# First hand-synchronised DLRM tower: table gathers, pairwise dot products, feature concatenation and a three-layer MLP across five engines

A Trainium2 kernel in raw Bass, reviewed for correctness before it was run.

## The reference

~~~python
import numpy as np
import jax
import jax.numpy as jnp
def _softmax(x, axis=-1):
    return jax.nn.softmax(x, axis=axis)
def _gelu(x):
    return jax.nn.gelu(x, approximate=True)
def _silu(x):
    return jax.nn.silu(x)
def _sigmoid(x):
    return jax.nn.sigmoid(x)
def _layernorm(x, axis=-1, eps=1e-05):
    m = jnp.mean(x, axis=axis, keepdims=True)
    v = jnp.var(x, axis=axis, keepdims=True)
    return (x - m) / jnp.sqrt(v + eps)
def _scatter_add(tgt, idx, src, axis=0):
    return tgt.at[idx].add(src)
def _segment_sum(src, seg, n):
    return jax.ops.segment_sum(src, seg, n)
kernel_name = 'mk_dlrm_tower_d1_rec_r8_3ec779'
def setup_inputs(seed: int=0):
    np.random.seed(seed)
    _w = jnp.asarray
    def _rec_inputs():
        import jax
        import jax.numpy as jnp
        _tk = jax.random.key(seed)
        dense_ctx = jax.random.normal(jax.random.fold_in(_tk, 190), (512, 16), jnp.float32)
        ids = jnp.stack([jax.random.randint(jax.random.fold_in(_tk, 200 + f), (512,), 0, v, jnp.int32) for f, v in enumerate([12500, 1250, 12500, 1000, 125000, 1250, 1000, 1000, 1000, 1000, 1250, 12500, 12500, 12500, 1250, 12500, 12500, 1250, 1000, 1000, 1250, 1250, 12500, 1250, 1250, 1000, 1000, 1250, 1250, 1000, 1000, 1250])], axis=1)
        tbl_0 = 0.05 * jax.random.normal(jax.random.fold_in(_tk, 500 + 0), (12500, 128), jnp.float32)
        tbl_1 = 0.05 * jax.random.normal(jax.random.fold_in(_tk, 500 + 1), (1250, 128), jnp.float32)
        tbl_2 = 0.05 * jax.random.normal(jax.random.fold_in(_tk, 500 + 2), (12500, 128), jnp.float32)
        tbl_3 = 0.05 * jax.random.normal(jax.random.fold_in(_tk, 500 + 3), (1000, 128), jnp.float32)
        tbl_4 = 0.05 * jax.random.normal(jax.random.fold_in(_tk, 500 + 4), (125000, 128), jnp.float32)
        tbl_5 = 0.05 * jax.random.normal(jax.random.fold_in(_tk, 500 + 5), (1250, 128), jnp.float32)
        tbl_6 = 0.05 * jax.random.normal(jax.random.fold_in(_tk, 500 + 6), (1000, 128), jnp.float32)
        tbl_7 = 0.05 * jax.random.normal(jax.random.fold_in(_tk, 500 + 7), (1000, 128), jnp.float32)
        tbl_8 = 0.05 * jax.random.normal(jax.random.fold_in(_tk, 500 + 8), (1000, 128), jnp.float32)
        tbl_9 = 0.05 * jax.random.normal(jax.random.fold_in(_tk, 500 + 9), (1000, 128), jnp.float32)
        tbl_10 = 0.05 * jax.random.normal(jax.random.fold_in(_tk, 500 + 10), (1250, 128), jnp.float32)
        tbl_11 = 0.05 * jax.random.normal(jax.random.fold_in(_tk, 500 + 11), (12500, 128), jnp.float32)
        tbl_12 = 0.05 * jax.random.normal(jax.random.fold_in(_tk, 500 + 12), (12500, 128), jnp.float32)
        tbl_13 = 0.05 * jax.random.normal(jax.random.fold_in(_tk, 500 + 13), (12500, 128), jnp.float32)
        tbl_14 = 0.05 * jax.random.normal(jax.random.fold_in(_tk, 500 + 14), (1250, 128), jnp.float32)
        tbl_15 = 0.05 * jax.random.normal(jax.random.fold_in(_tk, 500 + 15), (12500, 128), jnp.float32)
        tbl_16 = 0.05 * jax.random.normal(jax.random.fold_in(_tk, 500 + 16), (12500, 128), jnp.float32)
        tbl_17 = 0.05 * jax.random.normal(jax.random.fold_in(_tk, 500 + 17), (1250, 128), jnp.float32)
        tbl_18 = 0.05 * jax.random.normal(jax.random.fold_in(_tk, 500 + 18), (1000, 128), jnp.float32)
        tbl_19 = 0.05 * jax.random.normal(jax.random.fold_in(_tk, 500 + 19), (1000, 128), jnp.float32)
        tbl_20 = 0.05 * jax.random.normal(jax.random.fold_in(_tk, 500 + 20), (1250, 128), jnp.float32)
        tbl_21 = 0.05 * jax.random.normal(jax.random.fold_in(_tk, 500 + 21), (1250, 128), jnp.float32)
        tbl_22 = 0.05 * jax.random.normal(jax.random.fold_in(_tk, 500 + 22), (12500, 128), jnp.float32)
        tbl_23 = 0.05 * jax.random.normal(jax.random.fold_in(_tk, 500 + 23), (1250, 128), jnp.float32)
        tbl_24 = 0.05 * jax.random.normal(jax.random.fold_in(_tk, 500 + 24), (1250, 128), jnp.float32)
        tbl_25 = 0.05 * jax.random.normal(jax.random.fold_in(_tk, 500 + 25), (1000, 128), jnp.float32)
        tbl_26 = 0.05 * jax.random.normal(jax.random.fold_in(_tk, 500 + 26), (1000, 128), jnp.float32)
        tbl_27 = 0.05 * jax.random.normal(jax.random.fold_in(_tk, 500 + 27), (1250, 128), jnp.float32)
        tbl_28 = 0.05 * jax.random.normal(jax.random.fold_in(_tk, 500 + 28), (1250, 128), jnp.float32)
        tbl_29 = 0.05 * jax.random.normal(jax.random.fold_in(_tk, 500 + 29), (1000, 128), jnp.float32)
        tbl_30 = 0.05 * jax.random.normal(jax.random.fold_in(_tk, 500 + 30), (1000, 128), jnp.float32)
        tbl_31 = 0.05 * jax.random.normal(jax.random.fold_in(_tk, 500 + 31), (1250, 128), jnp.float32)
        _rk = jax.random.fold_in(_tk, 7)
        W_top1 = 0.0441942 * jax.random.normal(jax.random.fold_in(_tk, 801), (512, 512), jnp.float32)
        W_top2 = 0.0441942 * jax.random.normal(jax.random.fold_in(_tk, 802), (512, 256), jnp.float32)
        W_top3 = 0.0625 * jax.random.normal(jax.random.fold_in(_tk, 803), (256, 1), jnp.float32)
        b_top1 = jnp.zeros((512,), jnp.float32)
        b_top2 = jnp.zeros((256,), jnp.float32)
        return (dense_ctx, ids, tbl_0, tbl_1, tbl_2, tbl_3, tbl_4, tbl_5, tbl_6, tbl_7, tbl_8, tbl_9, tbl_10, tbl_11, tbl_12, tbl_13, tbl_14, tbl_15, tbl_16, tbl_17, tbl_18, tbl_19, tbl_20, tbl_21, tbl_22, tbl_23, tbl_24, tbl_25, tbl_26, tbl_27, tbl_28, tbl_29, tbl_30, tbl_31, W_top1, b_top1, W_top2, b_top2, W_top3)
    dense_ctx, ids, tbl_0, tbl_1, tbl_2, tbl_3, tbl_4, tbl_5, tbl_6, tbl_7, tbl_8, tbl_9, tbl_10, tbl_11, tbl_12, tbl_13, tbl_14, tbl_15, tbl_16, tbl_17, tbl_18, tbl_19, tbl_20, tbl_21, tbl_22, tbl_23, tbl_24, tbl_25, tbl_26, tbl_27, tbl_28, tbl_29, tbl_30, tbl_31, W_top1, b_top1, W_top2, b_top2, W_top3 = _rec_inputs()
    def _L0_rec_setup():
        import jax, jax.numpy as jnp
        import numpy as np
        B, F, D = (2048, 32, 128)
        key = jax.random.key(seed)
        inputs = jax.random.normal(key, (B, F, D), dtype=jnp.float32)
        return {'inputs': inputs}
    _L0_rec_all = _L0_rec_setup()
    _L0_rec_in = {k: v for k, v in _L0_rec_all.items() if k in ()}
    del _L0_rec_all
    return {'dense_ctx': dense_ctx, 'ids': ids, 'tbl_0': tbl_0, 'tbl_1': tbl_1, 'tbl_2': tbl_2, 'tbl_3': tbl_3, 'tbl_4': tbl_4, 'tbl_5': tbl_5, 'tbl_6': tbl_6, 'tbl_7': tbl_7, 'tbl_8': tbl_8, 'tbl_9': tbl_9, 'tbl_10': tbl_10, 'tbl_11': tbl_11, 'tbl_12': tbl_12, 'tbl_13': tbl_13, 'tbl_14': tbl_14, 'tbl_15': tbl_15, 'tbl_16': tbl_16, 'tbl_17': tbl_17, 'tbl_18': tbl_18, 'tbl_19': tbl_19, 'tbl_20': tbl_20, 'tbl_21': tbl_21, 'tbl_22': tbl_22, 'tbl_23': tbl_23, 'tbl_24': tbl_24, 'tbl_25': tbl_25, 'tbl_26': tbl_26, 'tbl_27': tbl_27, 'tbl_28': tbl_28, 'tbl_29': tbl_29, 'tbl_30': tbl_30, 'tbl_31': tbl_31, 'W_top1': W_top1, 'b_top1': b_top1, 'W_top2': W_top2, 'b_top2': b_top2, 'W_top3': W_top3}
def reference(dense_ctx, ids, tbl_0, tbl_1, tbl_2, tbl_3, tbl_4, tbl_5, tbl_6, tbl_7, tbl_8, tbl_9, tbl_10, tbl_11, tbl_12, tbl_13, tbl_14, tbl_15, tbl_16, tbl_17, tbl_18, tbl_19, tbl_20, tbl_21, tbl_22, tbl_23, tbl_24, tbl_25, tbl_26, tbl_27, tbl_28, tbl_29, tbl_30, tbl_31, W_top1, b_top1, W_top2, b_top2, W_top3):
    import jax
    import jax.numpy as jnp
    def _L0_rec_ref(inputs):
        import jax, jax.numpy as jnp
        import numpy as np
        B, F, D = (2048, 32, 128)
        dot_products = jnp.einsum('bfd,bgd->bfg', inputs, inputs)
        num_feas = inputs.shape[1]
        iu, ju = jnp.triu_indices(num_feas, k=1)
        return dot_products[:, iu, ju]
    e = jnp.stack([tbl_0[ids[:, 0]], tbl_1[ids[:, 1]], tbl_2[ids[:, 2]], tbl_3[ids[:, 3]], tbl_4[ids[:, 4]], tbl_5[ids[:, 5]], tbl_6[ids[:, 6]], tbl_7[ids[:, 7]], tbl_8[ids[:, 8]], tbl_9[ids[:, 9]], tbl_10[ids[:, 10]], tbl_11[ids[:, 11]], tbl_12[ids[:, 12]], tbl_13[ids[:, 13]], tbl_14[ids[:, 14]], tbl_15[ids[:, 15]], tbl_16[ids[:, 16]], tbl_17[ids[:, 17]], tbl_18[ids[:, 18]], tbl_19[ids[:, 19]], tbl_20[ids[:, 20]], tbl_21[ids[:, 21]], tbl_22[ids[:, 22]], tbl_23[ids[:, 23]], tbl_24[ids[:, 24]], tbl_25[ids[:, 25]], tbl_26[ids[:, 26]], tbl_27[ids[:, 27]], tbl_28[ids[:, 28]], tbl_29[ids[:, 29]], tbl_30[ids[:, 30]], tbl_31[ids[:, 31]]], axis=1)
    z = _L0_rec_ref(e)
    z = z.reshape(z.shape[0], -1)
    h = jnp.concatenate([z, dense_ctx], axis=1)
    h = jnp.maximum(h @ W_top1 + b_top1, 0.0)
    h = jnp.maximum(h @ W_top2 + b_top2, 0.0)
    y = h @ W_top3
    return y
_drawn_inputs = setup_inputs
def setup_inputs(seed=0):
    import zlib
    import numpy as np
    out = dict(_drawn_inputs(seed))
    spreads = {'b_top1': (0.0, 0.1), 'b_top2': (0.0, 0.1)}
    factors = {}
    for name, (base, spread) in spreads.items():
        noise = np.random.default_rng([zlib.crc32(name.encode()), seed]).standard_normal(out[name].shape)
        drawn = base * np.exp(spread * noise) if base else spread * noise
        out[name] = jnp.asarray(drawn.astype(out[name].dtype))
    for name, factor in factors.items():
        out[name] = (out[name] * factor).astype(out[name].dtype)
    return out
~~~

## The kernel

A first version; none has passed the check yet.

The kernel processes 512 samples in four batches of 128. It gathers 32 embedding rows per sample, transposes them on the TensorEngine and packs four samples into each 128x128 Gram matmul, so the diagonal 32x32 blocks hold every pairwise dot product. Those blocks are scattered into `zT` in a padded feature order, and `w1s` is zeroed and loaded in the same order, so no triangular extraction is needed. The dense features take the free slot, three matmul layers follow, and counting semaphores with two-deep buffers let the engines overlap.

~~~python
import concourse.bass as bass
from concourse import mybir
from contextlib import ExitStack
BATCH = 512
TABLES = 32
DIM = 128
DENSE = 16
P = 128
TILES = BATCH // P
QUADRANTS = 4
CHUNKS = TABLES // QUADRANTS
HID1, HID2 = 512, 256
H1B, H2B = HID1 // P, HID2 // P
TGROUP = 4
TGROUPS = TABLES // TGROUP
QUADS = P // QUADRANTS
GQ = 8
GROUNDS = QUADS // GQ
def dlrm_tower(nc, dense, ids, tables, w1, b1, w2, b2, w3, y):
    fp32 = mybir.dt.float32
    i32 = mybir.dt.int32
    ACT = mybir.ActivationFunctionType
    ALU = mybir.AluOpType
    ctx = ExitStack()
    with ctx:
        def sb(name, shape, dt=fp32):
            return ctx.enter_context(nc.sbuf_tensor(name, shape, dt))
        def pb(name, shape):
            return ctx.enter_context(nc.psum_tensor(name, shape, fp32))
        def sem(name):
            return ctx.enter_context(nc.semaphore(name))
        idx = sb("idx", [P, TILES, TABLES], i32)
        emb = sb("emb", [P, TILES, TABLES, DIM])
        embT = sb("embT", [P, 2, P, TABLES])
        ident = sb("ident", [P, P])
        den = sb("den", [P, TILES, DENSE])
        w1s = sb("w1s", [P, CHUNKS, HID1])
        w2s = sb("w2s", [P, H1B, HID2])
        w3s = sb("w3s", [P, H2B])
        b1s = sb("b1s", [P, H1B])
        b2s = sb("b2s", [P, H2B])
        zT = sb("zT", [P, 2, CHUNKS, P])
        h1 = sb("h1", [P, 2, H1B, P])
        h2 = sb("h2", [P, 2, H2B, P])
        ys = sb("ys", [1, BATCH])
        tp = [pb(f"tp{i}", [P, TGROUP, P]) for i in range(2)]
        gram = [pb(f"gram{i}", [P, GQ, P]) for i in range(2)]
        ps1 = pb("ps1", [P, H1B, P])
        ps2 = pb("ps2", [P, 4, P])
        idx_in = sem("idx_in")
        gathered = [[sem(f"gathered_{t}_{g}") for g in range(TGROUPS)] for t in range(TILES)]
        ident_zero = sem("ident_zero")
        ident_ready = sem("ident_ready")
        w1_zero = sem("w1_zero")
        w1_in = sem("w1_in")
        w_in = sem("w_in")
        den_in = sem("den_in")
        z_zero = sem("z_zero")
        tp_full = sem("tp_full")
        tp_even_out = sem("tp_even_out")
        tp_odd_out = sem("tp_odd_out")
        denT_full = sem("denT_full")
        denT_out = sem("denT_out")
        gram_full = sem("gram_full")
        gram_dve_out = sem("gram_dve_out")
        gram_act_out = sem("gram_act_out")
        l1_full = sem("l1_full")
        l1_out = sem("l1_out")
        l2_full = sem("l2_full")
        l2_out = sem("l2_out")
        l3_full = sem("l3_full")
        l3_out = sem("l3_out")
        y_out = sem("y_out")
        block = ctx.enter_context(nc.Block())
        @block.sync
        def _(sp):
            sp.dma_start(idx[:, :, :], ids.rearrange("(t p) f -> p t f", p=P)).then_inc(idx_in, 16)
            sp.dma_start(den[:, :, :], dense.rearrange("(t p) f -> p t f", p=P)).then_inc(den_in, 16)
            sp.wait_ge(w1_zero, 1)
            row = 0
            for f in range(TABLES - 1):
                j, c = f // CHUNKS, f % CHUNKS
                n = TABLES - 1 - f
                sp.dma_start(w1s[32 * j + f + 1:32 * j + TABLES, c, :], w1[row:row + n, :]).then_inc(w1_in, 16)
                row += n
            sp.dma_start(w1s[96:96 + DENSE, CHUNKS - 1, :], w1[row:row + DENSE, :]).then_inc(w1_in, 16)
            sp.dma_start(w2s[:, :, :], w2.rearrange("(k p) n -> p k n", p=P)).then_inc(w_in, 16)
            with nc.allow_non_contiguous_dma(reason="short vectors"):
                sp.dma_start(w3s[:, :], w3.rearrange("(k p) o -> p (k o)", p=P)).then_inc(w_in, 16)
                sp.dma_start(b1s[:, :], b1.rearrange("(k p) -> p k", p=P)).then_inc(w_in, 16)
                sp.dma_start(b2s[:, :], b2.rearrange("(k p) -> p k", p=P)).then_inc(w_in, 16)
            sp.wait_ge(l3_out, TILES)
            sp.dma_start(y.rearrange("b o -> o b"), ys[:, :]).then_inc(y_out, 16)
            sp.wait_ge(y_out, 16)
        @block.gpsimd
        def _(pool):
            pool.memset(ident[:, :], 0.0).then_inc(ident_zero, 1)
            pool.wait_ge(ident_zero, 1)
            pool.affine_select(out=ident[:, :], in_=ident[:, :], compare_op=ALU.not_equal, fill=1.0,
                               base=0, pattern=[[-1, P]], channel_multiplier=1).then_inc(ident_ready, 1)
            pool.wait_ge(idx_in, 16)
            for t in range(TILES):
                for f in range(TABLES):
                    pool.indirect_dma_start(emb[:, t, f, :], None, tables[f][:, :],
                                            bass.IndirectOffsetOnAxis(idx[:, t, f:f + 1], 0)
                                            ).then_inc(gathered[t][f // TGROUP], 16)
        def tp_copy(engine, copy, t, g):
            engine.wait_ge(tp_full, t * TGROUPS + g + 1)
            if t >= 2:
                engine.wait_ge(gram_full, GROUNDS * (t - 1))
            return copy(embT[:, t % 2, :, TGROUP * g:TGROUP * (g + 1)],
                        tp[g % 2][:, :, :].rearrange("p f b -> p b f"))
        def gram_copy(engine, copy, t, r, quadrants, done):
            n = t * GROUNDS + r
            engine.wait_ge(gram_full, n + 1)
            if t >= 2:
                engine.wait_ge(l1_full, t - 1)
            src = gram[n % 2]
            dst = zT[:, t % 2, :, :].rearrange("p c (q s) -> p s q c", s=QUADRANTS)
            for s in quadrants:
                for j in range(QUADRANTS):
                    m = CHUNKS if j < QUADRANTS - 1 else CHUNKS - 1
                    c0 = 32 * s + CHUNKS * j
                    last = copy(dst[32 * j:32 * j + 32, s, GQ * r:GQ * (r + 1), 0:m],
                                src[32 * s:32 * s + 32, :, c0:c0 + m])
            last.then_inc(done, 1)
        @block.vector
        def _(dve):
            nc.vector.memset(w1s[:, :, :], 0.0).then_inc(w1_zero, 1)
            nc.vector.memset(zT[96:128, :, CHUNKS - 1, :], 0.0).then_inc(z_zero, 1)
            for t in range(TILES):
                for g in range(0, TGROUPS, 2):
                    tp_copy(dve, nc.vector.tensor_copy, t, g).then_inc(tp_even_out, 1)
                dve.wait_ge(denT_full, t + 1)
                if t == 0:
                    dve.wait_ge(z_zero, 1)
                if t >= 2:
                    dve.wait_ge(l1_full, t - 1)
                nc.vector.tensor_copy(zT[96:96 + DENSE, t % 2, CHUNKS - 1, :], ps2[0:DENSE, 3, :]).then_inc(denT_out, 1)
                for r in range(GROUNDS):
                    gram_copy(dve, nc.vector.tensor_copy, t, r, (0, 1), gram_dve_out)
                if t == 0:
                    dve.wait_ge(w_in, 64)
                for hb in range(H1B):
                    dve.wait_ge(l1_full, t + 1)
                    last = nc.vector.tensor_scalar(h1[:, t % 2, hb, :], ps1[:, hb, :], b1s[:, hb:hb + 1], 0.0,
                                                   ALU.add, ALU.max)
                last.then_inc(l1_out, 1)
                dve.wait_ge(l2_full, t + 1)
                for ob in range(H2B):
                    last = nc.vector.tensor_scalar(h2[:, t % 2, ob, :], ps2[:, ob, :], b2s[:, ob:ob + 1], 0.0,
                                                   ALU.add, ALU.max)
                last.then_inc(l2_out, 1)
                dve.wait_ge(l3_full, t + 1)
                nc.vector.tensor_copy(ys[0:1, t * P:(t + 1) * P], ps2[0:1, 2, :]).then_inc(l3_out, 1)
        @block.scalar
        def _(act):
            for t in range(TILES):
                for g in range(1, TGROUPS, 2):
                    tp_copy(act, nc.scalar.copy, t, g).then_inc(tp_odd_out, 1)
                for r in range(GROUNDS):
                    gram_copy(act, nc.scalar.copy, t, r, (2, 3), gram_act_out)
        @block.tensor
        def _(pe):
            pe.wait_ge(ident_ready, 1)
            for t in range(TILES):
                for g in range(TGROUPS):
                    pe.wait_ge(gathered[t][g], 16 * TGROUP)
                    k = t * TGROUPS // 2 + g // 2
                    if k >= 1:
                        pe.wait_ge((tp_even_out, tp_odd_out)[g % 2], k)
                    for i in range(TGROUP):
                        last = nc.tensor.transpose(tp[g % 2][:, i, :], emb[:, t, TGROUP * g + i, :], ident[:, :])
                    last.then_inc(tp_full, 1)
                if t == 0:
                    pe.wait_ge(den_in, 16)
                if t >= 1:
                    pe.wait_ge(l3_out, t)
                nc.tensor.transpose(ps2[0:DENSE, 3, :], den[:, t, :], ident[:, :]).then_inc(denT_full, 1)
                pe.wait_ge(tp_even_out, (t + 1) * TGROUPS // 2)
                pe.wait_ge(tp_odd_out, (t + 1) * TGROUPS // 2)
                for r in range(GROUNDS):
                    n = t * GROUNDS + r
                    if n >= 2:
                        pe.wait_ge(gram_dve_out, n - 1)
                        pe.wait_ge(gram_act_out, n - 1)
                    for i in range(GQ):
                        q = GQ * r + i
                        quad = embT[:, t % 2, QUADRANTS * q:QUADRANTS * (q + 1), :].rearrange("p s f -> p (s f)")
                        last = nc.tensor.matmul(gram[n % 2][:, i, :], quad, quad, start=True, stop=True)
                    last.then_inc(gram_full, 1)
                if t == 0:
                    pe.wait_ge(w1_in, 16 * TABLES)
                    pe.wait_ge(w_in, 64)
                pe.wait_ge(denT_out, t + 1)
                pe.wait_ge(gram_dve_out, (t + 1) * GROUNDS)
                pe.wait_ge(gram_act_out, (t + 1) * GROUNDS)
                if t >= 1:
                    pe.wait_ge(l1_out, t)
                for hb in range(H1B):
                    for c in range(CHUNKS):
                        last = nc.tensor.matmul(ps1[:, hb, :], w1s[:, c, hb * P:(hb + 1) * P], zT[:, t % 2, c, :],
                                                start=(c == 0), stop=(c == CHUNKS - 1))
                last.then_inc(l1_full, 1)
                pe.wait_ge(l1_out, t + 1)
                for ob in range(H2B):
                    for hb in range(H1B):
                        last = nc.tensor.matmul(ps2[:, ob, :], w2s[:, hb, ob * P:(ob + 1) * P], h1[:, t % 2, hb, :],
                                                start=(hb == 0), stop=(hb == H1B - 1))
                last.then_inc(l2_full, 1)
                pe.wait_ge(l2_out, t + 1)
                for ob in range(H2B):
                    last = nc.tensor.matmul(ps2[0:1, 2, :], w3s[:, ob:ob + 1], h2[:, t % 2, ob, :],
                                            start=(ob == 0), stop=(ob == H2B - 1))
                last.then_inc(l3_full, 1)
_INS = (['dense_ctx', 'ids'] + [f'tbl_{f}' for f in range(TABLES)]
        + ['W_top1', 'b_top1', 'W_top2', 'b_top2', 'W_top3'])
def kernel(**inputs):
    import numpy as _np
    import concourse.bacc as _bacc
    from concourse import mybir as _mybir
    from concourse.bass_utils import run_bass_kernel_spmd as _run
    nc = _bacc.Bacc("TRN2", target_bir_lowering=False, num_devices=1)
    arrays, args = {}, {}
    for name in _INS:
        a = _np.ascontiguousarray(inputs[name])
        arrays[f"in_{name}"] = a
        args[name] = nc.dram_tensor(f"in_{name}", a.shape, _mybir.dt.from_np(a.dtype), kind="ExternalInput").ap()
    y = nc.dram_tensor("out_y", (BATCH, 1), _mybir.dt.float32, kind="ExternalOutput").ap()
    dlrm_tower(nc, args['dense_ctx'], args['ids'], [args[f'tbl_{f}'] for f in range(TABLES)],
               args['W_top1'], args['b_top1'], args['W_top2'], args['b_top2'], args['W_top3'], y)
    r = _run(nc, [arrays], core_ids=[0])
    return r.results[0]["out_y"]
~~~

## The check

The check is the build for the chip, then a run in the instruction-level simulator with its race detector on. The run must end, and the outputs must be finite and agree with the reference within bounds. The ways it can end:

A. it passes
B. a data race: two accesses to the same memory (SBUF, PSUM or DRAM) that nothing orders, a PSUM bank conflict among them
C. a semaphore race: a wait that different increments can meet, or an increment or clear that is not ordered with a wait and can change what the wait sees
D. deadlock or hang: instructions wait on each other for ever, whether the build finds the cycle, the simulator stops, or the run times out
E. NaN or inf turns up in an output or on the way
F. wrong values: finite, but they differ from the reference by more than the check allows
G. a read of memory that was never written or still holds another tile's data, or an access out of bounds
H. the build refuses the kernel: no space, an operand or instruction that the hardware rules do not allow, or a check of the builder such as low-precision accumulation
I. the chip stops the program with an error

## The review, before the run

**Feature layout.** `gram_copy` puts G[f', 8j+c] at `zT` partition 32j+f', chunk c. The weight loop sends the n = 31-f rows of feature f to `w1s[32 * j + f + 1:32 * j + TABLES, c, :]` with j = f//8 and c = f%8. Partition 32j+f' then holds pair (f, f') in `triu_indices` order.
- Rows sum to 496, and dense rows 496..511 land at partitions 96..111 of chunk 7.
- For j = 3, m = 7, so the Gram copies never touch that slot.
- Entries with f' <= f meet zero weights. `zT[112:128]` of chunk 7 is zeroed in both halves, so no unwritten bytes reach the matmul.
- Column 4q+s is the local batch index in `embT`, `zT` and `ys`.

**Gather and transposes.** Four DMAs of 16 meet `pe.wait_ge(gathered[t][g], 16 * TGROUP)`, the full total. Use k of a `tp` buffer waits for k evacuations on its own parity. DVE reads only `tp[0]` and ACT only `tp[1]`, so they use separate banks.

**`embT`.** DVE writes even groups and ACT odd ones, at disjoint addresses. Reuse at t >= 2 waits `gram_full >= 4(t-1)`, which is the last Gram round of t-2. PE waits for 4(t+1) on both output counters before the Gram matmuls.

**`gram`.** Round n overwrites round n-2 after both drain counters reach n-1. Each counter rises once per round, on the last of eight in-order copies. The [P, 8, 128] tile spans two banks, and each 512-byte matmul output stays inside one.

**Least trusted place.** DVE and ACT read the same `gram` bank with no order between them: `(0, 1), gram_dve_out` against `(2, 3), gram_act_out`. DVE touches PSUM partitions 0-63 and ACT 64-127. The Trainium skill's PSUM page says collisions are per bank and 32-partition quadrant, and that different quadrants of one bank run clean. This is safe unless the detector works on whole banks. Their `zT` writes interleave by s at 4-byte granularity but never share an element.

**`ps2`.** Four uses share this bank.
- The dense transpose waits `l3_out >= t`, which follows every earlier DVE read.
- Layer 2 runs after `denT_out >= t+1`, and layer 3 after `l2_out >= t+1`.
- Each start flag comes when no other group is open. It clears written-bits and leaves data, so `ps2[:, 0, :]` survives the start for ob = 1.

**`ps1`, `h1`, `h2`, `zT`.** `ps1` reuse waits `l1_out >= t`. `h1` and `h2` reuse follows from the earlier `l2_full` and `l3_full` waits. `zT` reuse waits `l1_full >= t-1`, which is the layer-1 read of t-2. The memset overlap with the dense copy is closed by `z_zero`.

**Weights.** The memset of `w1s` precedes its DMAs through `w1_zero`. There are 31 + 1 = 32 DMAs, or 512, which matches `16 * TABLES`. Four DMAs give `w_in` 64. No wait sits at a partial DMA count.

**Deadlock.** SP issues `idx` and `den` before it waits on DVE's first memset. At t >= 1, PE's `l3_out` wait needs only DVE work whose inputs PE has already posted. ACT depends only on `tp_full`, `gram_full` and `l1_full`. SP's wait of 4 on `l3_out` matches four increments.

**Space and operands.** SBUF use is roughly 133 KiB per partition. PSUM is exactly eight banks: 2 + 4 + 1 + 1. All compute partition starts are 0, 32, 64 or 96 with legal spans. PSUM data is fp32 throughout, and Pool never touches PSUM. The bias columns are loaded under `allow_non_contiguous_dma`. The grouping `"(k p) o -> p (k o)"` merges a size-one axis and is the only mild builder doubt. About 55 semaphores are used, out of the 256 on the core, of which some are reserved.

**Identity and numerics.** `affine_select` keeps zero where p - i is nonzero and fills 1.0 on the diagonal, after `ident_zero`. All arithmetic is fp32, and bias plus ReLU is one `tensor_scalar`. The y DMA is waited for.

Chances: A 76%, B 9%, C 2%, D 2%, E 1%, F 3%, G 1%, H 5%, I 1%.

Forecast: A.

## The result

The version passed the check.

## Why

The version passed. No earlier try and no run with a part left out is shown, so the reasons below come from reading the code. Every broken variant named is not run.

**Two engines reading one `gram` bank.** No semaphore orders DVE's copies against ACT's. The split is by `s`: DVE takes `(0, 1)`, PSUM partitions 0-63, and ACT takes `(2, 3)`, partitions 64-127. `src[32 * s:32 * s + 32, :, c0:c0 + m]` therefore keeps them in different quadrants of the bank. A split by `j` would have put both engines in the same quadrants, an unordered bank conflict (not run).

**`gram` reuse.** Round n reuses the tile of round n-2, and `pe.wait_ge(gram_dve_out, n - 1)` with its ACT twin means that rounds 0 to n-2 are drained. A wait for n-2 would let PE overwrite a tile still being read (not run).

**Several starts in one bank.** Four Gram matmuls, and likewise four transposes, share a bank. The Trainium skill's PSUM page says that a start clears written-bits and not data, so the earlier slices keep their values. In `ps1` and `ps2`, each accumulating group ends before the next one starts. Interleaving the `hb` groups with a start each would replace partial sums (not run).

**The dense slot.** For j = 3 the copy width is `CHUNKS - 1`, so no Gram copy reaches partitions 96-127 of chunk 7. With width 8, feature column 31 would land on the dense rows, and ACT's share in a trip's first two rounds would have no order against DVE's dense copy (not run).

**Zeroed padding.** The `zT` memset covers both halves. DVE's dense copy at t = 0 waits on `z_zero`, and PE waits on `denT_out` before layer 1, so the zeros reach PE in order. Without that memset, layer 1 would read partitions 112-127 of chunk 7 unwritten, which zero weights do not excuse (not run). The `w1s` memset reaches PE through `w1_zero`, then the weight DMAs, then `pe.wait_ge(w1_in, 16 * TABLES)`.

**DMA counts.** Each gather group has its own semaphore, and its wait of 64 is the full total of four DMAs. `w1_in` is waited at 512 and `w_in` at 64, also full totals. One semaphore for a whole batch with partial waits could have been met by increments of other gathers (not run).

**`embT` and `zT` halves.** At t >= 2, `GROUNDS * (t - 1)` is the count after the last Gram round of trip t-2, and `l1_full` at `t - 1` is its layer 1. PE also waits for `(t + 1) * TGROUPS // 2` on both output counters, so the Gram matmuls see all eight groups.

**Progress.** For t >= 1, PE's wait `l3_out >= t` comes after it posted `l3_full` for trip t-1, and DVE's matching copy needs nothing later from PE.

**Not settled.** The pass does not tell whether the detector compares PSUM accesses by quadrant, or whether the two engines' copies overlapped in time at all. Nor does it tell which waits are needed. DVE's dense copy precedes its Gram copies, for example, so `gram_dve_out` may already imply `denT_out` if DVE completes in order.

## On a chip

The unordered DVE and ACT reads of one `gram` bank rest on the quadrant rule and measurements in the Trainium skill's PSUM page; this kernel itself was not run on a chip. Nothing shown tells whether the simulator models the limited descriptor space on the Pool queue, through which the code sends 128 gathers of 128 rows each.

## The review in hindsight

The forecast was right. The deciding step was to compare the PSUM partitions of the two engines, "DVE touches PSUM partitions 0-63 and ACT 64-127", with the quadrant rule. That answered the only bank sharing that no semaphore orders. The review also left a stated remainder there, a detector that works on whole banks, and a 9% chance for B suits that.

The layout walk was equally useful. It took one pair from `gram_copy` to `zT` and to its `w1s` row, counted 496 pair rows plus 16 dense rows, and found the slot that the width for j = 3 leaves free. That answered the layout part of F.

Two arguments stop short. "The memset overlap with the dense copy is closed by `z_zero`" covers the DVE side only; PE's read of the zeros is ordered by `pe.wait_ge(denT_out, t + 1)`, which the review does not connect to it. The line on `h1` and `h2` reuse gives its conclusion without trip numbers. Both conclusions hold.

The builder doubt over `"(k p) o -> p (k o)"` came to nothing, as the build accepted it.

## What to carry to other kernels

When two engines drain one PSUM tile without a semaphore between them, write down the partitions each one reads and check that they fall in different 32-partition quadrants. Where several DMAs share a semaphore, check that no wait on it can be met by different increments; a wait at the full total of all of them, as here, cannot. When operands are padded in place of an index list, follow one real element and one padding element to the matmul, and check that the padding is written on both sides and ordered before the read.
